# Per-token expert gated mixing followed by a scaled SwiGLU MLP block

A Trainium2 kernel in raw Bass, and a series of changes to it. Each change is traced through the code, then its result is given.

The kernel sorts 2048 tokens by expert into 19 padded tiles, gathers each tile's rows, normalizes them and runs two products against that expert's context, with a gated residual update between gather and store. A second phase normalizes the stored rows in four blocks of four tiles and runs a gate, up and down MLP over eleven chunks. Operands are split into high and low float32r halves: the scalar engine writes the high half, the vector engine the low half, and the tensor engine sums several passes in PSUM. A flag computed on the device decides whether the passes over the low weight halves are needed. The engines run separate instruction streams, ordered only by semaphores that count finished steps, such as `y_done`, `hlo_ready`, `xt_done` and `rows_ready`.

## The inputs

The reference program's inputs, by name, type and shape:

~~~text
x: float32 [4, 512, 512]
itok_BxS_13_99985: int32 [4, 512]
ctx_2048: float32 [4, 512, 512]
g_xattn: float32 [1]
g_ffn: float32 [1]
L0_ffn_gate_w: float32 [1408, 512]
L0_ffn_up_w: float32 [1408, 512]
L0_ffn_down_w: float32 [512, 1408]
L0_ffn_gate_s: float32 [1408]
L0_ffn_up_s: float32 [1408]
L0_ffn_down_s: float32 [512]
~~~

## The kernel

This version passes the check below. Parts that the changes do not touch are left out, as marked.

~~~python
from contextlib import ExitStack
import concourse.bass as bass
from concourse import mybir
from concourse.bass import ds
F32 = mybir.dt.float32
F32R = mybir.dt.float32r
FP16 = mybir.dt.float16
I32 = mybir.dt.int32
U32 = mybir.dt.uint32
ALU = mybir.AluOpType
ACT = mybir.ActivationFunctionType
AX = mybir.AxisListType.X
P = 128
TOKENS = 2048
D = 512
KC = D // P
EXPERTS = 4
VOCAB = 25000
PER_EXPERT = VOCAB // EXPERTS
TILES = TOKENS // P
STEPS = TILES + EXPERTS - 1
CT = TOKENS // P
INTER = 1408
IC = INTER // P
BLOCK = 4
BLOCKS = TILES // BLOCK
PIECE = INTER // 2
PIECES = 2 * KC * 2
RING = 6
ROWS = 8
RAWS = 4
EPS = 1e-5
LO_BITS = (1 << 12) - 1
PASSES = [(0, 0), (1, 0), (0, 1)]
CTX_WORDS = EXPERTS * KC * 2 * D
XBUF_WORDS = BLOCK * 2 * D
PREP_AT = {5: 0, 6: 1, 7: 2, 8: 3}
def ring_slot(k):
    return (k + 4) % RING
def row_slot(b, t):
    return (RING + BLOCK * b + t) % ROWS
def build(nc, x, ids, ctxT, g_x, g_f, guT, dwT, gate_s, up_s, down_s, out):
    scratch = nc.dram_tensor("x1_rows", [2 * TOKENS + STEPS * P, D], F32).ap()
# ... lines 44 to 47 left out
    with ExitStack() as ctx:
        def sb(name, shape, dt):
            return ctx.enter_context(nc.sbuf_tensor(name, shape, dt))
        def psum(name):
            return ctx.enter_context(nc.psum_tensor(name, [P, D], F32))
        def sem(name):
            return ctx.enter_context(nc.semaphore(name))
# ... lines 55 to 93 left out
        def rt(name, shape, dt):
            count = 1
            for n in shape[1:]:
                count *= n
            at = route_at[0]
            route_at[0] = (at + count * (2 if dt == FP16 else 4) + 31) // 32 * 32
            assert route_at[0] <= wgu_base + wgu_bytes - ctx_in_bytes
            return nc.alloc_sbuf_tensor_at(name, shape, dt, offset=at)
# ... lines 102 to 133 left out
        table = rt("table", [P, 3, STEPS], F32)
        empty = rt("empty", [P, 2, STEPS], F32)
        owner = rt("owner", [1, 4, STEPS], F32)
        bank = [psum(f"bank{n}") for n in range(8)]
        z_ps, y_ps, g_ps, u_ps = bank[0], bank[1], bank[0], bank[1]
        acc_ps = bank[2:6]
        xt_ps, ht_ps = bank[6], bank[7]
        def hslot(c):
            return hp[2 if c == IC - 1 else c % 2]
        def xbuf(b):
            base = CTX_WORDS - XBUF_WORDS * (b % 2)
            return work[:, ds(base, XBUF_WORDS)]
        def xpart(b, u, s):
            base = CTX_WORDS - XBUF_WORDS * (b % 2)
            return work[:, ds(base + (2 * u + s) * D, D)]
        def hpart(s, last=False):
            if last:
                return hp[0][:, s, :]
            return work[:, CTX_WORDS + (2 + s) * D:CTX_WORDS + (3 + s) * D]
        def ctx_w(e, c, s):
            return work[:, ds(e * (KC * 2 * D) + (c * 2 + s) * D, D)]
        def down_w(c, s):
            return work[:, (c * 2 + s) * D:(c * 2 + s + 1) * D]
        names = """ids_in small_in consts route_pe route_sb route_step tables_ready
            piece_landed piece_hi piece_lo down_hi down_lo x_landed stored rows_a rows_b
            bn_parts bn_mv var_ready rstd_ready xn_ready xt_done xhi_ready xlo_ready
            z_done y_done silu_ready h_ready ht_done hhi_ready hlo_ready u_done d_done rows_ready
            scaled gates_ready dsb_ready ctx_hi ctx_lo out_stored index_now held
            check_landed bits_done sums_done loose_step loose_ready loose_counted flag_ready
            acc_done oidx_ready table_loaded""".split()
        S = {n: sem(n) for n in names}
# ... lines 165 to 167 left out
        def hold(eng):
            eng.sem_inc(S["held"])
        block = ctx.enter_context(nc.Block())
        @block.sync
        def _(sp):
# ... lines 173 to 181 left out
            def piece_at(q):
                return sp.snap(q % RAWS), sp.snap(q // 2), sp.snap(q % 2), sp.snap(q - RAWS + 1), sp.snap(16 * q)
            def piece(at, row, half_):
                sp.dma_start(raw[:, ds(at, 1), :], gu_v[:, ds(row, 1), ds(half_, 1), :])\
                  .then_inc(S["piece_landed"], 16)
# ... lines 187 to 190 left out
            def check_row(c):
                sp.dma_start(checked[:, ds(c % 2, 1), :], dw_v[ds(c, 1)].bitcast(I32)
                             .rearrange("c p h -> p c h")).then_inc(S["check_landed"], 16)
# ... lines 194 to 196 left out
            def next_piece(q):
                *at, split, all_before = piece_at(q)
                sp.wait_ge(S["piece_landed"], all_before)
                hold(sp)
                sp.wait_ge(S["piece_lo"], split)
                hold(sp)
                piece(*at)
# ... lines 204 to 213 left out
            def load_rows(b):
                for half_, landed in enumerate((S["rows_a"], S["rows_b"])):
                    t = BLOCK * b + 2 * half_
                    at = row_slot(b, 2 * half_)
                    sp.dma_start(rows[:, at:at + 2, :], x1_v[:, t:t + 2, :]).then_inc(landed, 16)
                    if b == 0 and half_ == 0:
                        sp.wait_ge(S["stored"], 16 * 16)
# ... lines 221 to 236 left out
        def _(pool):
            pool.memset(half[:, :], -0.5).then_inc(S["consts"], 1)
            pool.memset(ident[:, :], 0.0).then_inc(S["consts"], 1)
            pool.memset(ones16[:, :], 1.0).then_inc(S["consts"], 1)
# ... lines 241 to 255 left out
            def gather(at, index):
                pool.indirect_dma_start(
                    rows[:, at, :], None, x, bass.IndirectOffsetOnAxis(ap=index, axis=0))\
                    .then_inc(S["x_landed"], 16)
            def store(at, index):
                pool.indirect_dma_start(
                    scratch, bass.IndirectOffsetOnAxis(ap=index, axis=0), rows[:, at, :], None)\
                    .then_inc(S["stored"], 16)
            def inverse_std(m):
                pool.wait_ge(S["var_ready"], m + 1)
                pool.tensor_tensor(rstd[:, 0:1], ve[:, 0:1], half[:, :], ALU.pow)\
                    .then_inc(S["rstd_ready"], 1)
            def first_inverse_std(t):
                pool.wait_ge(S["var_ready"], STEPS + t + 2)
                pool.tensor_tensor(rstd[:, 1 + t:3 + t], ve[:, 1 + t:3 + t],
                                   half[:, :].to_broadcast([P, 2]), ALU.pow).then_inc(S["rstd_ready"], 2)
            pool.wait_ge(S["tables_ready"], 1)
            for k in range(5):
# ... lines 274 to 281 left out
            gather(ring_slot(5), gidx[:, 5:6])
            pool.wait_ge(S["rows_ready"], 1)
            store(ring_slot(0), sidx[:, 0:1])
            with pool.Fori(0, 2) as i:
                for j in range(RING):
# ... lines 287 to 294 left out
                    gather(ring_slot(2 + j + 4), inow[:, 0:1])
                    pool.wait_ge(S["rows_ready"], k)
                    hold(pool)
                    store(ring_slot(2 + j - 1), inow[:, 1:2])
            for k in range(14, STEPS + 1):
# ... lines 300 to 307 left out
                pool.wait_ge(S["stored"], 16 * (k - 1))
                pool.wait_ge(S["rows_ready"], k)
                store(ring_slot(k - 1), sidx[:, k - 1:k])
            pool.wait_ge(S["oidx_ready"], 1)
            for b in range(BLOCKS):
# ... lines 313 to 315 left out
                for u in range(BLOCK):
                    n, t = BLOCK * b + u, (u + 2) % BLOCK
                    pool.wait_ge(S["rows_ready"], STEPS + n + 1)
                    if b + 1 < BLOCKS:
                        if n:
                            pool.wait_ge(S["out_stored"], 16 * n)
                        done = S["out_stored"]
                    else:
                        done = last_stored[t]
                    pool.indirect_dma_start(
                        out, bass.IndirectOffsetOnAxis(ap=oidx[:, BLOCK * b + t:BLOCK * b + t + 1], axis=0),
                        rows[:, row_slot(b, t), :], None).then_inc(done, 16)
        @block.scalar
        def _(act):
            act.wait_ge(S["consts"], 1)
            act.activation(gg[:, 0:1], half[:, :], ACT.Silu).then_inc(S["table_loaded"], 1)
            for e in range(EXPERTS):
                act.wait_ge(ctx_landed[e], 16)
                for c in range(KC):
                    act.activation(ctx_w(e, c, 0), ctx_in[:, e, c, :], ACT.Copy).then_inc(S["ctx_hi"], 1)
            act.wait_ge(S["small_in"], 16 * 5)
            act.activation(tg[:, :], gg[:, :], ACT.Tanh).then_inc(S["gates_ready"], 1)
            def x_hi(m, b, u, turned=xt_ps):
                act.wait_ge(S["xt_done"], m + 1)
                act.activation(xpart(b, u, 0), turned[:, :], ACT.Copy).then_inc(S["xhi_ready"], 1)
            def h_hi(k, last=False):
                act.wait_ge(S["ht_done"], k + 1)
                act.activation(hpart(0, last), ht_ps[:, :], ACT.Copy).then_inc(S["hhi_ready"], 1)
            def silu(k):
                act.wait_ge(S["z_done"], k + 1)
                act.activation(sh[:, :], z_ps[:, :], ACT.Silu).then_inc(S["silu_ready"], 1)
            def piece_hi(q):
                act.wait_ge(S["piece_landed"], 16 * (q + 1))
                act.activation(wgu[:, ds(q // 2, 1), 0, ds(q % 2 * PIECE, PIECE)],
                               raw[:, ds(q % RAWS, 1), :], ACT.Copy).then_inc(S["piece_hi"], 1)
            def piece_sum(q):
                act.wait_ge(S["piece_lo"], q + 1)
                act.activation(junk[:, :], wgu[:, ds(q // 2, 1), 1, ds(q % 2 * PIECE, PIECE)].bitcast(F32),
                               ACT.Abs, accum_out=lo_sums[:, ds(q, 1)]).then_inc(S["sums_done"], 1)
            x_hi(0, 0, 0)
            silu(0)
            x_hi(1, 0, 0)
            with act.Fori(1, PIECES + 1) as k:
                h_hi(k - 1)
                piece_hi(k - 1)
                silu(k)
                x_hi(k + 1, 0, 0)
                piece_sum(k - 1)
            h_hi(16)
            silu(17)
            x_hi(18, 0, 0)
            h_hi(17)
            x_hi(19, 0, 2, bank[2])
            x_hi(20, 0, 3, bank[3])
            silu(18)
            x_hi(21, 0, 0, bank[4])
            act.wait_ge(S["y_done"], STEPS - 1)
            x_hi(22, 0, 1, bank[5])
            h_hi(18, last=True)
            def down_hi(c):
                act.wait_ge(down_landed[c % 4], 16 * (c // 4 + 1))
                act.activation(down_w(c, 0), rows[:, 2 + c % 4, :], ACT.Copy).then_inc(S["down_hi"], 1)
            def chunk(b, c):
                n = STEPS + IC * b + c
                act.wait_ge(S["z_done"], n + 1)
                act.wait_ge(S["hlo_ready"], n)
                act.activation(sh[:, :], g_ps[:, :], ACT.Silu, scale=gs[:, 0, c:c + 1])\
                   .then_inc(S["silu_ready"], 1)
                act.wait_ge(S["h_ready"], n + 1)
                act.activation(hslot(c)[:, 0, :], sh[:, :], ACT.Copy).then_inc(S["hhi_ready"], 1)
            def mlp_block(b, first=False, last=False):
                for c in range(IC):
                    chunk(b, c)
                    if first:
                        for d in range(3 * c, min(3 * c + 3, IC)):
                            down_hi(d)
                    if c - 1 in PREP_AT and not last:
                        t = PREP_AT[c - 1]
                        x_hi(STEPS + BLOCK * (b + 1) + t, b + 1, (t + 2) % BLOCK)
            mlp_block(0, first=True)
            with act.Fori(1, BLOCKS - 1) as b:
                mlp_block(b)
            mlp_block(BLOCKS - 1, last=True)
        @block.vector
        def _(dve):
            steps = [0]
            def then(ins):
                steps[0] += 1
                ins.then_inc(S["route_step"], 1)
                dve.wait_ge(S["route_step"], steps[0])
# ... lines 406 to 410 left out
            for e in range(1, EXPERTS):
                ins = dve.tensor_scalar(at_least[:, e, :], ids_f[:, :], float(PER_EXPERT * e), None,
                                        ALU.is_ge)
            then(ins)
            then(dve.tensor_tensor(of[:, :, :], at_least[:, 0:EXPERTS, :], at_least[:, 1:EXPERTS + 1, :],
                                   ALU.subtract))
            dve.tensor_tensor_scan(seen[:, :, :].rearrange("p e c -> p (e c)"), ones_f[:, :],
                                   of[:, :, :].rearrange("p e c -> p (e c)"), 0.0, ALU.mult, ALU.add)
# ... lines 419 to 436 left out
            def by_token(a):
                return a[:, :].unsqueeze(2).to_broadcast([P, EXPERTS, CT])
# ... lines 439 to 451 left out
            def per(a, n):
                return a.unsqueeze(2).to_broadcast([P, CT, n])
            def across(n):
                return iota_p[:, 0:n].unsqueeze(1).to_broadcast([P, CT, n])
# ... lines 456 to 461 left out
            dve.tensor_scalar(owner[:, 0, :], tile_at[:, :], pad_end[0:1, 0:1], None, ALU.is_ge)
            then(dve.tensor_scalar(owner[:, 1, :], tile_at[:, :], pad_end[0:1, 1:2], None, ALU.is_ge))
            then(dve.tensor_tensor(owner[:, 0, :], owner[:, 0, :], owner[:, 1, :], ALU.add))
            then(dve.scalar_tensor_tensor(out=owner[:, 2, :], in0=tile_at[:, :],
                                          scalar=pad_end[0:1, 2:3], in1=owner[:, 0, :],
                                          op0=ALU.is_ge, op1=ALU.add))
            then(dve.tensor_scalar(owner[:, 3, :], tile_at[:, :], pad_end[0:1, 3:4], None, ALU.is_ge))
            dve.tensor_copy(tiles[:, :, :], owner[:, 2:4, :])
            dve.wait_ge(S["route_pe"], 2)
            then(dve.tensor_copy(table[:, :, :].rearrange("p a k -> p (a k)"), bank[3][:, 0:3 * STEPS]))
            dve.tensor_copy(gidx[:, :], table[:, 1, :])
            then(dve.tensor_scalar(empty[:, 0, :], table[:, 0, :], -1.0, 1.0, ALU.mult, ALU.add))
            then(dve.tensor_tensor(empty[:, 1, :], empty[:, 0, :], dump[:, :], ALU.mult))
            dve.tensor_tensor(sidx[:, :], empty[:, 1, :], table[:, 2, :], ALU.add)\
               .then_inc(S["tables_ready"], 1)
            dve.memset(low_bits, 0).then_inc(S["bits_done"], 1)
            def ctx_lo(n):
                dve.wait_ge(S["ctx_hi"], n + 1)
                dve.tensor_tensor(ctx_w(n // KC, n % KC, 1), ctx_in[:, n // KC, n % KC, :],
                                  ctx_w(n // KC, n % KC, 0).bitcast(F32), ALU.subtract)\
                   .then_inc(S["ctx_lo"], 1)
            def stats(m, at):
                dve.bn_stats(bn[:, 0, :], rows[:, ds(at, 1), :]).then_inc(S["bn_parts"], 1)
                dve.wait_ge(S["bn_parts"], m + 1)
                hold(dve)
                dve.bn_aggr(mv[:, 0, :], bn[:, 0, :]).then_inc(S["bn_mv"], 1)
                dve.wait_ge(S["bn_mv"], m + 1)
                dve.tensor_scalar(ve[:, 0:1], mv[:, 0, 1:2], EPS, None, ALU.add)\
                   .then_inc(S["var_ready"], 1)
            def norm(m, at):
                dve.wait_ge(S["rstd_ready"], m + 1)
                dve.wait_ge(S["xt_done"], m) if not isinstance(m, int) or m else None
                dve.tensor_scalar(xn[:, :], rows[:, ds(at, 1), :], mv[:, 0, 0:1], rstd[:, 0:1],
                                  ALU.subtract, ALU.mult).then_inc(S["xn_ready"], 1)
            def first_stats(t):
                m = STEPS + t
                for i in range(2):
                    dve.bn_stats(bn[:, i, :], rows[:, row_slot(0, t + i), :]).then_inc(S["bn_parts"], 1)
                for i in range(2):
                    dve.wait_ge(S["bn_parts"], m + i + 1)
                    dve.bn_aggr(mv[:, 1 + t + i, :], bn[:, i, :]).then_inc(S["bn_mv"], 1)
                dve.wait_ge(S["bn_mv"], m + 2)
                dve.tensor_scalar(ve[:, 1 + t:3 + t], mv[:, 1 + t:3 + t, 1], EPS, None, ALU.add)\
                   .then_inc(S["var_ready"], 2)
            def first_norm(t):
                m = STEPS + t
                dve.wait_ge(S["rstd_ready"], m + 1)
                if t:
                    dve.wait_ge(S["xt_done"], m - 1)
                dve.tensor_scalar((tmp, xn)[t % 2][:, :], rows[:, row_slot(0, t), :],
                                  mv[:, 1 + t, 0:1], rstd[:, 1 + t:2 + t],
                                  ALU.subtract, ALU.mult).then_inc(S["xn_ready"], 1)
            def x_lo(m, b, u, turned=xt_ps):
                dve.wait_ge(S["xhi_ready"], m + 1)
                dve.tensor_tensor(xpart(b, u, 1), turned[:, :], xpart(b, u, 0).bitcast(F32), ALU.subtract)\
                   .then_inc(S["xlo_ready"], 1)
            def landed(k):
                dve.wait_ge(S["x_landed"], 16 * (k + 1))
            def hidden(k):
                dve.wait_ge(S["silu_ready"], k + 1)
                dve.tensor_tensor(sh[:, :], z_ps[:, :], sh[:, :], ALU.mult).then_inc(S["h_ready"], 1)
            def h_lo(k, last=False):
                dve.wait_ge(S["hhi_ready"], k + 1)
                dve.tensor_tensor(hpart(1, last), ht_ps[:, :], hpart(0, last).bitcast(F32), ALU.subtract)\
                   .then_inc(S["hlo_ready"], 1)
            def update(k):
                at = ring_slot(k)
                dve.wait_ge(S["y_done"], k + 1)
                dve.scalar_tensor_tensor(out=rows[:, ds(at, 1), :], in0=y_ps[:, :].unsqueeze(1),
                                         scalar=tg[:, 0:1], in1=rows[:, ds(at, 1), :],
                                         op0=ALU.mult, op1=ALU.add).then_inc(S["rows_ready"], 1)
            def piece_lo(q):
                dve.wait_ge(S["piece_hi"], q + 1)
                at = ds(q % 2 * PIECE, PIECE)
                dve.tensor_tensor(wgu[:, ds(q // 2, 1), 1, at], raw[:, ds(q % RAWS, 1), :],
                                  wgu[:, ds(q // 2, 1), 0, at].bitcast(F32), ALU.subtract)\
                   .then_inc(S["piece_lo"], 1)
            def check(c):
                dve.wait_ge(S["check_landed"], 16 * (c + 1))
                dve.wait_ge(S["bits_done"], c + 1)
                dve.scalar_tensor_tensor(out=low_bits.unsqueeze(1), in0=checked[:, ds(c % 2, 1), :],
                                         scalar=LO_BITS, in1=low_bits.unsqueeze(1),
                                         op0=ALU.bitwise_and, op1=ALU.bitwise_or)\
                   .then_inc(S["bits_done"], 1)
            def step(k):
                h_lo(k - 1)
                norm(k + 1, ring_slot(k + 1))
                landed(k + 2)
                stats(k + 2, ring_slot(k + 2))
                piece_lo(k - 1)
                hidden(k)
                x_lo(k + 1, 0, 0)
                update(k - 1)
            for n in range(5):
                ctx_lo(n)
# ... lines 557 to 560 left out
            for n in range(6, 9):
                ctx_lo(n)
            x_lo(0, 0, 0)
            for n in range(9, EXPERTS * KC):
                ctx_lo(n)
# ... lines 566 to 573 left out
            dve.tensor_tensor(is_high2[:, :, :], is_high2[:, :, :], per(token[:, :], TILES), ALU.mult)\
               .then_inc(S["route_sb"], 1)
            hidden(0)
            x_lo(1, 0, 0)
            dve.wait_ge(S["gates_ready"], 1)
            dve.tensor_scalar(dsb[:, :], dsb[:, :], tg[:, 1:2], None, ALU.mult).then_inc(S["dsb_ready"], 1)
            dve.wait_ge(S["route_pe"], 3)
            dve.tensor_copy(oidx[:, :], bank[4][:, 0:TILES]).then_inc(S["oidx_ready"], 1)
            with dve.Fori(1, IC + 1) as k:
                step(k)
                check(k - 1)
            dve.wait_ge(S["bits_done"], IC + 1)
            dve.tensor_reduce(loose[:, 1:2], low_bits, AX, ALU.max).then_inc(S["loose_step"], 1)
            with dve.Fori(IC + 1, PIECES + 1) as k:
                step(k)
            h_lo(16)
            norm(18, ring_slot(18))
            dve.wait_ge(S["rows_a"], 16)
            first_stats(0)
            hidden(17)
            x_lo(18, 0, 0)
            dve.wait_ge(S["loose_step"], 1)
            first_norm(0)
            first_norm(1)
            dve.wait_ge(S["sums_done"], PIECES)
            dve.tensor_reduce(loose[:, 0:1], lo_sums[:, :], AX, ALU.add).then_inc(S["loose_step"], 1)
            update(16)
            dve.wait_ge(S["loose_step"], 2)
            dve.tensor_tensor(loose[:, 2:3], loose[:, 0:1], loose[:, 1:2], ALU.add)\
               .then_inc(S["loose_step"], 1)
            h_lo(17)
            dve.wait_ge(S["loose_step"], 3)
            dve.tensor_scalar(loose[:, 3:4], loose[:, 2:3], 0.0, None, ALU.not_equal)\
               .then_inc(S["loose_ready"], 1)
            x_lo(19, 0, 2, bank[2])
            dve.wait_ge(S["rows_b"], 16)
            first_stats(2)
            x_lo(20, 0, 3, bank[3])
            first_norm(2)
            first_norm(3)
            hidden(18)
            dve.wait_ge(S["loose_counted"], 1)
            dve.tensor_scalar(flag[:, :], ht_ps[0:1, 0:1], 0.0, None, ALU.is_lt)\
               .then_inc(S["flag_ready"], 1)
            x_lo(21, 0, 0, bank[4])
            x_lo(22, 0, 1, bank[5])
            update(17)
            h_lo(18, last=True)
            update(18)
            def down_lo(c):
                dve.wait_ge(S["down_hi"], c + 1)
                dve.tensor_tensor(down_w(c, 1), rows[:, 2 + c % 4, :], down_w(c, 0).bitcast(F32),
                                  ALU.subtract).then_inc(S["down_lo"], 1)
            def chunk(b, c):
                n = STEPS + IC * b + c
                dve.wait_ge(S["silu_ready"], n + 1)
                dve.wait_ge(S["u_done"], n - STEPS + 1)
                dve.scalar_tensor_tensor(out=sh[:, :], in0=u_ps[:, :], scalar=gs[:, 1, c:c + 1],
                                         in1=sh[:, :], op0=ALU.mult, op1=ALU.mult)\
                   .then_inc(S["h_ready"], 1)
                dve.wait_ge(S["hhi_ready"], n + 1)
                dve.tensor_tensor(hslot(c)[:, 1, :], sh[:, :],
                                  hslot(c)[:, 0, :].bitcast(F32), ALU.subtract)\
                   .then_inc(S["hlo_ready"], 1)
            def prepare(b, t):
                m = STEPS + BLOCK * b + t
                at = row_slot(b, t)
                if t == 0:
                    dve.wait_ge(S["rows_a"], 16 * (b + 1))
                if t == 2:
                    dve.wait_ge(S["rows_b"], 16 * (b + 1))
                stats(m, at)
                norm(m, at)
            def scale(b, u):
                n = BLOCK * b + u
                buf = (tmp, xn)[u % 2]
                dve.wait_ge(S["acc_done"], n + 1)
                if u >= 2:
                    dve.wait_ge(S["rows_ready"], STEPS + n - 1)
                dve.tensor_tensor(buf[:, :].unsqueeze(1), acc_ps[u][:, :].unsqueeze(1),
                                  dsb[:, :].unsqueeze(1), ALU.mult).then_inc(S["scaled"], 1)
            def add(b, u):
                at = row_slot(b, (u + 2) % BLOCK)
                dve.wait_ge(S["scaled"], BLOCK * (b + 1) + u + 1)
                dve.tensor_tensor(rows[:, ds(at, 1), :], rows[:, ds(at, 1), :],
                                  (tmp, xn)[u % 2][:, :].unsqueeze(1), ALU.add)\
                   .then_inc(S["rows_ready"], 1)
            def finish(b):
                dve.wait_ge(S["rows_ready"], STEPS + BLOCK * b)
                for u in range(0, BLOCK, 2):
                    scale(b, u)
                    scale(b, u + 1)
                    add(b, u)
                    add(b, u + 1)
            def mlp_block(b, first=False, last=False):
                for c in range(IC):
                    chunk(b, c)
# ... lines 671 to 673 left out
                    if c == 0 and not first:
                        dve.wait_ge(S["xt_done"], STEPS + BLOCK * (b + 1))
                        finish(b - 1)
                    if c - 1 in PREP_AT and not last:
                        t = PREP_AT[c - 1]
                        x_lo(STEPS + BLOCK * (b + 1) + t, b + 1, (t + 2) % BLOCK)
                    if c in PREP_AT and not last:
                        if PREP_AT[c] == 0:
                            dve.wait_ge(S["rows_ready"], STEPS + BLOCK * b)
                        prepare(b + 1, PREP_AT[c])
            dve.sem_inc(S["scaled"], BLOCK)
            mlp_block(0, first=True)
            with dve.Fori(1, BLOCKS - 1) as b:
                mlp_block(b)
            mlp_block(BLOCKS - 1, last=True)
            finish(BLOCKS - 1)
        @block.tensor
        def _(pe):
            pe.wait_ge(S["consts"], 9)
            pe.wait_ge(S["route_sb"], 1)
            pe.matmul(bank[2][:, 0:EXPERTS], tri[:, :], here16[:, :], start=True, stop=True)
            pe.matmul(bank[2][:, EXPERTS:2 * EXPERTS], ones16[:, :], here16[:, :], start=True, stop=True)\
              .then_inc(S["route_pe"], 1)
            pe.wait_ge(S["route_sb"], 2)
            for c in range(CT):
                mm = pe.matmul(bank[3][:, 0:3 * STEPS], is_low[0][:, c, :],
                               is_high[:, c, :, :].rearrange("p a k -> p (a k)"),
                               start=c == 0, stop=c == CT - 1)
            mm.then_inc(S["route_pe"], 1)
            def first_turn_x(t):
                pe.wait_ge(S["xn_ready"], STEPS + t + 1)
                for c in range(KC):
                    mm = pe.transpose(bank[2 + t][:, c * P:(c + 1) * P],
                                      (tmp, xn)[t % 2][:, c * P:(c + 1) * P], ident[:, :])
                mm.then_inc(S["xt_done"], 1)
            def turn_x(m):
                pe.wait_ge(S["xn_ready"], m + 1)
                if not isinstance(m, int) or m:
                    pe.wait_ge(S["xlo_ready"], m)
                for c in range(KC):
                    mm = pe.transpose(xt_ps[:, c * P:(c + 1) * P], xn[:, c * P:(c + 1) * P], ident[:, :])
                mm.then_inc(S["xt_done"], 1)
            def expert_product(out_ps, part, e):
                last = len(PASSES) * KC - 1
                for n in range(last + 1):
                    (s, w), c = PASSES[n // KC], n % KC
                    mm = pe.matmul(out_ps[:, :], part(s)[:, c * P:(c + 1) * P], ctx_w(e, c, w),
                                   start=n == 0, stop=n == last)
                return mm
            def expert(k):
                return pe.value_load(tiles[0:1, 0, ds(k, 1)], min_val=0, max_val=EXPERTS - 1)
            def first_product(k):
                expert_product(z_ps, lambda s: xpart(0, 0, s), expert(k)).then_inc(S["z_done"], 1)
            def turn_h(k):
                pe.wait_ge(S["h_ready"], k + 1)
                for c in range(KC):
                    mm = pe.transpose(ht_ps[:, c * P:(c + 1) * P], sh[:, c * P:(c + 1) * P], ident[:, :])
                mm.then_inc(S["ht_done"], 1)
            def second_product(k, tiles_done=1):
                expert_product(y_ps, lambda s: hpart(s, last=isinstance(k, int) and k == STEPS - 1),
                               expert(k)).then_inc(S["y_done"], tiles_done)
            def before_first(k):
                pe.wait_ge(S["xlo_ready"], k + 1)
            def before_second(k):
                pe.wait_ge(S["hlo_ready"], k + 1)
                if not isinstance(k, int) or k:
                    pe.wait_ge(S["rows_ready"], k)
            turn_x(0)
            pe.wait_ge(S["tables_ready"], 1)
            pe.wait_ge(S["ctx_lo"], EXPERTS * KC)
            before_first(0)
            first_product(0)
            turn_x(1)
            pe.wait_ge(S["route_sb"], 3)
            for c in range(CT):
                mm = pe.matmul(bank[4][:, 0:TILES], is_low[1][:, c, :], is_high2[:, c, :],
                               start=c == 0, stop=c == CT - 1)
            mm.then_inc(S["route_pe"], 1)
            turn_h(0)
            with pe.Fori(1, PIECES + 1) as k:
                before_first(k)
                first_product(k)
                turn_x(k + 1)
                before_second(k - 1)
                second_product(k - 1)
                turn_h(k)
            before_first(17)
            first_product(17)
            turn_x(18)
            before_second(16)
            second_product(16)
            turn_h(17)
            first_turn_x(0)
            first_turn_x(1)
            before_first(18)
            def last_tiles(empty):
                if empty:
                    pe.sem_inc(S["z_done"], 1)
                else:
                    first_product(18)
                before_second(17)
                pe.wait_ge(S["loose_ready"], 1)
                pe.matmul(ht_ps[0:1, 0:1], loose[:, 3:4], half[:, :], start=True, stop=True)\
                  .then_inc(S["loose_counted"], 1)
                second_product(17, 2 if empty else 1)
                first_turn_x(2)
                first_turn_x(3)
                pe.wait_ge(S["flag_ready"], 1)
                turn_h(18)
                if not empty:
                    before_second(18)
                    second_product(18)
            no_18 = pe.value_load(tiles[0:1, 1, STEPS - 1:STEPS], min_val=0, max_val=1)
            with pe.If(no_18 > 0):
                last_tiles(empty=True)
            with pe.Else():
                last_tiles(empty=False)
            def inner_product(out_ps, b, row, c, passes):
                last = len(passes) * KC - 1
                for n in range(last + 1):
                    (w, s), h = passes[n // KC], n % KC
                    moving = xbuf(b).rearrange("p (u s h j) -> p s h u j", u=BLOCK, s=2, h=KC)[:, s, h]
                    mm = pe.matmul(out_ps[:, :], wgu[:, row + h, w, c * P:(c + 1) * P], moving,
                                   start=n == 0, stop=n == last)
                return mm
            def down_product(b, c, passes):
                pe.wait_ge(S["hlo_ready"], STEPS + IC * b + c + 1)
                pe.wait_ge(S["down_lo"], c + 1)
                for u in range(BLOCK):
                    if c == 0:
                        pe.wait_ge(S["scaled"], BLOCK * b + u + 1)
                    for n, (w, s) in enumerate(passes):
                        mm = pe.matmul(acc_ps[u][:, :], hslot(c)[:, s, u * P:(u + 1) * P],
                                       down_w(c, w), start=c == 0 and n == 0,
                                       stop=c == IC - 1 and n == len(passes) - 1)
                    if c == IC - 1:
                        mm.then_inc(S["acc_done"], 1)
            def second_mlp(passes):
                with pe.Fori(0, BLOCKS) as b:
                    pe.wait_ge(S["xlo_ready"], STEPS + BLOCK * (b + 1))
                    for c in range(IC):
                        n = STEPS + IC * b + c
                        pe.wait_ge(S["silu_ready"], n)
                        inner_product(g_ps, b, 0, c, passes).then_inc(S["z_done"], 1)
                        if c == 0:
                            pe.wait_ge(S["rows_ready"], STEPS)
                        pe.wait_ge(S["h_ready"], n)
                        inner_product(u_ps, b, KC, c, passes).then_inc(S["u_done"], 1)
                        if c - 1 in PREP_AT:
                            with pe.If(b < BLOCKS - 1):
                                turn_x(STEPS + BLOCK * (b + 1) + PREP_AT[c - 1])
                        if c:
                            down_product(b, c - 1, passes)
                        else:
                            with pe.If(b > 0):
                                down_product(b - 1, IC - 1, passes)
                down_product(BLOCKS - 1, IC - 1, passes)
            pe.wait_ge(S["flag_ready"], 1)
            has_lo = pe.value_load(flag[0:1, 0:1], min_val=0, max_val=1)
            with pe.If(has_lo > 0):
                second_mlp([(0, 0), (1, 0), (0, 1)])
            with pe.Else():
                second_mlp([(0, 0), (0, 1)])
def kernel(x, itok_BxS_13_99985, ctx_2048, g_xattn, g_ffn, L0_ffn_gate_w, L0_ffn_up_w,
           L0_ffn_down_w, L0_ffn_gate_s, L0_ffn_up_s, L0_ffn_down_s):
    import numpy as np
    import concourse.bacc as bacc
    from concourse.bass_utils import run_bass_kernel_spmd
    x, ids, ctx, gate, up, down = (np.asarray(a) for a in (
        x, itok_BxS_13_99985, ctx_2048, L0_ffn_gate_w, L0_ffn_up_w, L0_ffn_down_w))
# ... lines 844 to 854 left out
    }
    nc = bacc.Bacc("TRN2", target_bir_lowering=False, num_devices=1)
    args = [nc.dram_tensor(n, a.shape, mybir.dt.from_np(a.dtype), kind="ExternalInput").ap()
            for n, a in arrays.items()]
    out = nc.dram_tensor("out", (TOKENS, D), F32, kind="ExternalOutput").ap()
    build(nc, *args, out)
    r = run_bass_kernel_spmd(nc, [arrays], core_ids=[0])
    return r.results[0]["out"].reshape(4, TOKENS // 4, D)
~~~

## The check

Each version is built for the chip and then run in the instruction-level simulator with its race detector on. The run must end, and the outputs must be finite and agree with the reference within bounds. A version can fail by a data race (a PSUM bank conflict among them), a semaphore race, a deadlock, NaN or inf, wrong values, a read of memory that it has not written, or a refusal by the build. The simulator fills memory that was never written with NaN and refuses most reads of bytes that still belong to an earlier tile.

## Change 1, to the kernel above

~~~diff
--- before.py
+++ after.py
@@ -146,9 +146,7 @@
         def xpart(b, u, s):
             base = CTX_WORDS - XBUF_WORDS * (b % 2)
             return work[:, ds(base + (2 * u + s) * D, D)]
-        def hpart(s, last=False):
-            if last:
-                return hp[0][:, s, :]
+        def hpart(s):
             return work[:, CTX_WORDS + (2 + s) * D:CTX_WORDS + (3 + s) * D]
         def ctx_w(e, c, s):
             return work[:, ds(e * (KC * 2 * D) + (c * 2 + s) * D, D)]
@@ -338,9 +336,9 @@
             def x_hi(m, b, u, turned=xt_ps):
                 act.wait_ge(S["xt_done"], m + 1)
                 act.activation(xpart(b, u, 0), turned[:, :], ACT.Copy).then_inc(S["xhi_ready"], 1)
-            def h_hi(k, last=False):
+            def h_hi(k):
                 act.wait_ge(S["ht_done"], k + 1)
-                act.activation(hpart(0, last), ht_ps[:, :], ACT.Copy).then_inc(S["hhi_ready"], 1)
+                act.activation(hpart(0), ht_ps[:, :], ACT.Copy).then_inc(S["hhi_ready"], 1)
             def silu(k):
                 act.wait_ge(S["z_done"], k + 1)
                 act.activation(sh[:, :], z_ps[:, :], ACT.Silu).then_inc(S["silu_ready"], 1)
@@ -368,10 +366,11 @@
             x_hi(19, 0, 2, bank[2])
             x_hi(20, 0, 3, bank[3])
             silu(18)
+            h_hi(18)
             x_hi(21, 0, 0, bank[4])
-            act.wait_ge(S["y_done"], STEPS - 1)
+            act.wait_ge(S["hlo_ready"], STEPS)
+            act.wait_ge(S["y_done"], STEPS)
             x_hi(22, 0, 1, bank[5])
-            h_hi(18, last=True)
             def down_hi(c):
                 act.wait_ge(down_landed[c % 4], 16 * (c // 4 + 1))
                 act.activation(down_w(c, 0), rows[:, 2 + c % 4, :], ACT.Copy).then_inc(S["down_hi"], 1)
@@ -520,9 +519,9 @@
             def hidden(k):
                 dve.wait_ge(S["silu_ready"], k + 1)
                 dve.tensor_tensor(sh[:, :], z_ps[:, :], sh[:, :], ALU.mult).then_inc(S["h_ready"], 1)
-            def h_lo(k, last=False):
+            def h_lo(k):
                 dve.wait_ge(S["hhi_ready"], k + 1)
-                dve.tensor_tensor(hpart(1, last), ht_ps[:, :], hpart(0, last).bitcast(F32), ALU.subtract)\
+                dve.tensor_tensor(hpart(1), ht_ps[:, :], hpart(0).bitcast(F32), ALU.subtract)\
                    .then_inc(S["hlo_ready"], 1)
             def update(k):
                 at = ring_slot(k)
@@ -609,16 +608,16 @@
             dve.wait_ge(S["rows_b"], 16)
             first_stats(2)
             x_lo(20, 0, 3, bank[3])
+            hidden(18)
             first_norm(2)
             first_norm(3)
-            hidden(18)
+            x_lo(21, 0, 0, bank[4])
+            h_lo(18)
             dve.wait_ge(S["loose_counted"], 1)
-            dve.tensor_scalar(flag[:, :], ht_ps[0:1, 0:1], 0.0, None, ALU.is_lt)\
+            dve.tensor_scalar(flag[:, :], z_ps[0:1, 0:1], 0.0, None, ALU.is_lt)\
                .then_inc(S["flag_ready"], 1)
-            x_lo(21, 0, 0, bank[4])
+            update(17)
             x_lo(22, 0, 1, bank[5])
-            update(17)
-            h_lo(18, last=True)
             update(18)
             def down_lo(c):
                 dve.wait_ge(S["down_hi"], c + 1)
@@ -730,8 +729,7 @@
                     mm = pe.transpose(ht_ps[:, c * P:(c + 1) * P], sh[:, c * P:(c + 1) * P], ident[:, :])
                 mm.then_inc(S["ht_done"], 1)
             def second_product(k, tiles_done=1):
-                expert_product(y_ps, lambda s: hpart(s, last=isinstance(k, int) and k == STEPS - 1),
-                               expert(k)).then_inc(S["y_done"], tiles_done)
+                expert_product(y_ps, hpart, expert(k)).then_inc(S["y_done"], tiles_done)
             def before_first(k):
                 pe.wait_ge(S["xlo_ready"], k + 1)
             def before_second(k):
@@ -772,14 +770,13 @@
                 else:
                     first_product(18)
                 before_second(17)
+                second_product(17, 2 if empty else 1)
+                turn_h(18)
                 pe.wait_ge(S["loose_ready"], 1)
-                pe.matmul(ht_ps[0:1, 0:1], loose[:, 3:4], half[:, :], start=True, stop=True)\
+                pe.matmul(z_ps[0:1, 0:1], loose[:, 3:4], half[:, :], start=True, stop=True)\
                   .then_inc(S["loose_counted"], 1)
-                second_product(17, 2 if empty else 1)
                 first_turn_x(2)
                 first_turn_x(3)
-                pe.wait_ge(S["flag_ready"], 1)
-                turn_h(18)
                 if not empty:
                     before_second(18)
                     second_product(18)
~~~

The change keeps step 18's hidden halves in `hpart` instead of `hp[0]`, moves the loose-count matmul from `ht_ps` to `z_ps`, and reorders the last tile's work on three engines. Two things are to be checked: whether `x_hi(22, 0, 1)` overwrites `hpart` only after `h_lo(18)` and every second product have read it, and whether the reordered waits around `turn_h(18)`, `h_lo(18)` and `loose_counted` form no cycle.

`hpart(s)` begins at word `CTX_WORDS + (2 + s) * D`, 17408 or 17920, which is also `xpart(0, 1, s)`. `h_lo` runs for steps 0 to 18, so `act.wait_ge(S["hlo_ready"], STEPS)` needs `h_lo(18)`, which waited for `h_hi(18)`. `y_done` reaches 19 with `second_product(18)`, or on the empty branch with the double increment of `second_product(17, 2 if empty else 1)`, after which no product reads `hpart`. `x_hi(22, 0, 1, bank[5])` stands behind both waits. `h_hi(18)` needs `turn_h(18)`, issued behind `second_product(17)`; the Trainium skill's page "TensorE: Matmul & The Clock Gate" says matmuls complete in program order.

`turn_h(18)` needs `hidden(18)`, whose `silu(18)` needs the 19th `z_done`, raised ahead of `before_second(17)`. Both readers of `z_ps` thus precede the loose matmul. `loose_ready` is raised ahead of `hidden(18)`. Tile 21's `x_lo`, `h_lo(18)` and the flag need `first_turn_x(2)`, `turn_h(18)` and that matmul, none of which waits for the flag. `update(17)` then releases `before_second(18)`, so no circle closes.

Verdict: it passes the check.

Result: the version passed the check.

## Change 2, on top of change 1

~~~diff
--- before.py
+++ after.py
@@ -368,7 +368,6 @@
             silu(18)
             h_hi(18)
             x_hi(21, 0, 0, bank[4])
-            act.wait_ge(S["hlo_ready"], STEPS)
             act.wait_ge(S["y_done"], STEPS)
             x_hi(22, 0, 1, bank[5])
             def down_hi(c):
@@ -505,8 +504,7 @@
             def first_norm(t):
                 m = STEPS + t
                 dve.wait_ge(S["rstd_ready"], m + 1)
-                if t:
-                    dve.wait_ge(S["xt_done"], m - 1)
+                dve.wait_ge(S["xt_done"], m if t == 1 else m - 1)
                 dve.tensor_scalar((tmp, xn)[t % 2][:, :], rows[:, row_slot(0, t), :],
                                   mv[:, 1 + t, 0:1], rstd[:, 1 + t:2 + t],
                                   ALU.subtract, ALU.mult).then_inc(S["xn_ready"], 1)
@@ -611,14 +609,14 @@
             hidden(18)
             first_norm(2)
             first_norm(3)
-            x_lo(21, 0, 0, bank[4])
-            h_lo(18)
             dve.wait_ge(S["loose_counted"], 1)
-            dve.tensor_scalar(flag[:, :], z_ps[0:1, 0:1], 0.0, None, ALU.is_lt)\
+            dve.tensor_scalar(flag[:, :], bank[5][0:1, 0:1], 0.0, None, ALU.is_lt)\
                .then_inc(S["flag_ready"], 1)
             update(17)
+            h_lo(18)
+            x_lo(21, 0, 0, bank[4])
+            update(18)
             x_lo(22, 0, 1, bank[5])
-            update(18)
             def down_lo(c):
                 dve.wait_ge(S["down_hi"], c + 1)
                 dve.tensor_tensor(down_w(c, 1), rows[:, 2 + c % 4, :], down_w(c, 0).bitcast(F32),
@@ -728,14 +726,20 @@
                 for c in range(KC):
                     mm = pe.transpose(ht_ps[:, c * P:(c + 1) * P], sh[:, c * P:(c + 1) * P], ident[:, :])
                 mm.then_inc(S["ht_done"], 1)
-            def second_product(k, tiles_done=1):
-                expert_product(y_ps, hpart, expert(k)).then_inc(S["y_done"], tiles_done)
+            def second_product(k):
+                expert_product(y_ps, hpart, expert(k)).then_inc(S["y_done"], 1)
             def before_first(k):
                 pe.wait_ge(S["xlo_ready"], k + 1)
             def before_second(k):
                 pe.wait_ge(S["hlo_ready"], k + 1)
                 if not isinstance(k, int) or k:
                     pe.wait_ge(S["rows_ready"], k)
+            def unless_empty(k, product, done):
+                empty = pe.value_load(tiles[0:1, 1, k:k + 1], min_val=0, max_val=1)
+                with pe.If(empty < 1):
+                    product(k)
+                with pe.Else():
+                    pe.sem_inc(S[done], 1)
             turn_x(0)
             pe.wait_ge(S["tables_ready"], 1)
             pe.wait_ge(S["ctx_lo"], EXPERTS * KC)
@@ -764,27 +768,18 @@
             first_turn_x(0)
             first_turn_x(1)
             before_first(18)
-            def last_tiles(empty):
-                if empty:
-                    pe.sem_inc(S["z_done"], 1)
-                else:
-                    first_product(18)
-                before_second(17)
-                second_product(17, 2 if empty else 1)
-                turn_h(18)
-                pe.wait_ge(S["loose_ready"], 1)
-                pe.matmul(z_ps[0:1, 0:1], loose[:, 3:4], half[:, :], start=True, stop=True)\
-                  .then_inc(S["loose_counted"], 1)
-                first_turn_x(2)
-                first_turn_x(3)
-                if not empty:
-                    before_second(18)
-                    second_product(18)
-            no_18 = pe.value_load(tiles[0:1, 1, STEPS - 1:STEPS], min_val=0, max_val=1)
-            with pe.If(no_18 > 0):
-                last_tiles(empty=True)
-            with pe.Else():
-                last_tiles(empty=False)
+            unless_empty(18, first_product, "z_done")
+            pe.wait_ge(S["loose_ready"], 1)
+            pe.matmul(bank[5][0:1, 0:1], loose[:, 3:4], half[:, :], start=True, stop=True)\
+              .then_inc(S["loose_counted"], 1)
+            before_second(17)
+            second_product(17)
+            turn_h(18)
+            first_turn_x(2)
+            pe.wait_ge(S["flag_ready"], 1)
+            first_turn_x(3)
+            before_second(18)
+            unless_empty(18, second_product, "y_done")
             def inner_product(out_ps, b, row, c, passes):
                 last = len(passes) * KC - 1
                 for n in range(last + 1):
@@ -812,8 +807,6 @@
                         n = STEPS + IC * b + c
                         pe.wait_ge(S["silu_ready"], n)
                         inner_product(g_ps, b, 0, c, passes).then_inc(S["z_done"], 1)
-                        if c == 0:
-                            pe.wait_ge(S["rows_ready"], STEPS)
                         pe.wait_ge(S["h_ready"], n)
                         inner_product(u_ps, b, KC, c, passes).then_inc(S["u_done"], 1)
                         if c - 1 in PREP_AT:
@@ -825,7 +818,7 @@
                             with pe.If(b > 0):
                                 down_product(b - 1, IC - 1, passes)
                 down_product(BLOCKS - 1, IC - 1, passes)
-            pe.wait_ge(S["flag_ready"], 1)
+            pe.wait_ge(S["rows_ready"], STEPS)
             has_lo = pe.value_load(flag[0:1, 0:1], min_val=0, max_val=1)
             with pe.If(has_lo > 0):
                 second_mlp([(0, 0), (1, 0), (0, 1)])
~~~

The change branches per product through `unless_empty`, moves the loose count to `bank[5]`, reorders the tail, and drops, hoists or alters several waits. Two things are to be checked: whether `y_done` reaches `STEPS`, on either branch, only after `h_lo(18)` and the second products have finished with `hpart`, and whether `flag` is read from `bank[5]` before `first_turn_x(3)` overwrites it, without a cycle of waits.

`second_product(0)` to `second_product(17)` raise `y_done` to 18. The 19th increment comes from `unless_empty(18, second_product, "y_done")`, by the product's last matmul or by `pe.sem_inc`. Both branches follow `before_second(18)`, which waits for `hlo_ready` at 19, raised by `h_lo(18)`, and for `rows_ready` at 18, raised by `update(17)` after `y_done` reached 18. At 19, therefore, `h_lo(18)` and every second product are finished with `hpart`.

The loose matmul writes `bank[5]`, the flag reads it after `loose_counted`, and `first_turn_x(3)` stands behind `pe.wait_ge(S["flag_ready"], 1)`. Before the flag, the vector engine needs `silu(18)` and `xt_done` at 20 and 21, all served by tensor work issued ahead of that matmul. `first_norm(1)` waits for 20, from `first_turn_x(0)`, which itself waits only for the `xn_ready` of `first_norm(0)`.

After the flag, `update(17)`, `h_lo(18)` and tile 21's `x_lo` need `second_product(17)`, `turn_h(18)` and `first_turn_x(2)`, all ahead of the flag wait. The hoisted `rows_ready` wait at 19 puts `update(18)` before any write of `u_ps`.

Verdict: it passes the check.

Result: the version passed the check.

## Change 3, on top of change 1

~~~diff
--- before.py
+++ after.py
@@ -825,7 +825,7 @@
                             with pe.If(b > 0):
                                 down_product(b - 1, IC - 1, passes)
                 down_product(BLOCKS - 1, IC - 1, passes)
-            pe.wait_ge(S["flag_ready"], 1)
+            pe.wait_ge(S["rows_ready"], STEPS)
             has_lo = pe.value_load(flag[0:1, 0:1], min_val=0, max_val=1)
             with pe.If(has_lo > 0):
                 second_mlp([(0, 0), (1, 0), (0, 1)])
~~~

The change makes the tensor engine wait for `rows_ready` at `STEPS`, instead of `flag_ready`, before it loads `flag`. Two things are to be checked: whether `rows_ready` at `STEPS` implies that the `flag` write and its read of `z_ps` have completed, and whether `update(18)` can reach that count without anything the tensor engine issues after the wait.

The vector engine issues the flag's `tensor_scalar`, then `update(17)`, `x_lo(22, 0, 1, bank[5])` and `update(18)`. `update` runs for steps 0 to 18 and adds one to `rows_ready` each time, so 19 is the increment attached to `update(18)`. The Trainium skill's page "PSUM — Partial Sum Buffer" calls the VectorE queue strict FIFO and says that an increment attached to an engine instruction fires on its completion. The one-element flag instruction is three vector instructions ahead of that increment, so its read of `z_ps` and its write of `flag` are done when `pe.value_load(flag[0:1, 0:1], ...)` runs.

`update(18)` waits for `y_done` at 19, raised inside `last_tiles` by `second_product(17, 2)` or `second_product(18)`. Ahead of it, `x_lo(22, ...)` needs `x_hi(22, ...)`, which needs `xt_done` at 23 from `first_turn_x(3)`, `hlo_ready` at 19 and `y_done` at 19. `h_lo(18)` needs `turn_h(18)`. All of this tensor work is issued in `last_tiles`, ahead of the new wait, so the count is reached without the tensor engine passing it.

Verdict: it passes the check.

Result: the version passed the check.

## Change 4, on top of change 2

~~~diff
--- before.py
+++ after.py
@@ -504,7 +504,8 @@
             def first_norm(t):
                 m = STEPS + t
                 dve.wait_ge(S["rstd_ready"], m + 1)
-                dve.wait_ge(S["xt_done"], m if t == 1 else m - 1)
+                if t:
+                    dve.wait_ge(S["xt_done"], m - 1)
                 dve.tensor_scalar((tmp, xn)[t % 2][:, :], rows[:, row_slot(0, t), :],
                                   mv[:, 1 + t, 0:1], rstd[:, 1 + t:2 + t],
                                   ALU.subtract, ALU.mult).then_inc(S["xn_ready"], 1)
~~~

The change restores the earlier wait in `first_norm`: none for tile 0, and `xt_done` at `m - 1` for the other tiles. Two things are to be checked: whether `xt_done` at `m - 1` shows that `turn_x(18)` has finished reading `xn` before `first_norm(1)` writes it, and whether `first_norm(0)` may write `tmp` with no wait on `xt_done`.

`turn_x` runs for steps 0 to 18 and adds one to `xt_done` on the last of its four transposes, giving 19. For tile 1, `m` is 20, so the threshold is 19, the increment of `turn_x(18)`. `turn_x(18)` is the last transpose call that reads the `xn` of step 18, and matmuls complete in program order, so all four reads are over when `first_norm(1)` writes `xn`.

`first_norm(0)` writes `tmp`. The transposes counted by the first 19 `xt_done` increments read `xn`, not `tmp`. The first transpose of `tmp` is `first_turn_x(0)`, which waits for `xn_ready` at 20, the increment that `first_norm(0)` itself raises. Tile 2 writes `tmp` again behind `xt_done` at 20, which is `first_turn_x(0)`. Tile 3 writes `xn` behind 21, which is `first_turn_x(1)`. Every overwrite thus follows the transposes of the contents it replaces, and a lower threshold adds no wait that could close a circle.

Verdict: it passes the check.

Result: the version passed the check.

## Change 5, on top of change 2

~~~diff
--- before.py
+++ after.py
@@ -818,7 +818,7 @@
                             with pe.If(b > 0):
                                 down_product(b - 1, IC - 1, passes)
                 down_product(BLOCKS - 1, IC - 1, passes)
-            pe.wait_ge(S["rows_ready"], STEPS)
+            pe.wait_ge(S["flag_ready"], 1)
             has_lo = pe.value_load(flag[0:1, 0:1], min_val=0, max_val=1)
             with pe.If(has_lo > 0):
                 second_mlp([(0, 0), (1, 0), (0, 1)])
~~~

The change makes the tensor engine wait for `flag_ready`, instead of `rows_ready` at `STEPS`, before it loads `flag` and enters `second_mlp`. Two things are to be checked: whether `update(18)` has finished reading `y_ps` before `inner_product` writes the same bank as `u_ps`, and whether the remaining waits order `hidden(18)`'s read of `z_ps` before `inner_product` writes `g_ps`.

`update(18)` reads `y_ps`, which is `bank[1]` and also `u_ps`. On the vector engine it is followed by `x_lo(22, 0, 1, bank[5])`. `x_lo` runs for 0 to 22, so that call raises `xlo_ready` to 23. In `second_mlp`, block 0 begins with `pe.wait_ge(S["xlo_ready"], STEPS + BLOCK * (b + 1))`, that is 23, ahead of both products. The Trainium skill's page "PSUM — Partial Sum Buffer" calls the VectorE queue strict FIFO, so the completed `x_lo(22, ...)` has `update(18)` in front of it, and its read of the bank is over. Both calls need `y_done` at 19 and `xt_done` at 23 or less, raised by tensor work issued ahead of the flag load.

`hidden(18)` reads `z_ps`, which is `g_ps`, and raises `h_ready` to 19. `turn_h(18)` waits for 19 on the tensor queue, long before `second_mlp`. `silu(18)`, the other reader, is covered by `pe.wait_ge(S["silu_ready"], n)` with `n` at 19. `flag` itself is covered directly by `flag_ready`, so both banks and the flag are ordered.

Verdict: it passes the check.

Result: the version passed the check.

## Change 6, to the kernel above

~~~diff
--- before.py
+++ after.py
@@ -609,16 +609,16 @@
             dve.wait_ge(S["rows_b"], 16)
             first_stats(2)
             x_lo(20, 0, 3, bank[3])
+            hidden(18)
             first_norm(2)
             first_norm(3)
-            hidden(18)
+            x_lo(21, 0, 0, bank[4])
+            h_lo(18)
             dve.wait_ge(S["loose_counted"], 1)
-            dve.tensor_scalar(flag[:, :], ht_ps[0:1, 0:1], 0.0, None, ALU.is_lt)\
+            dve.tensor_scalar(flag[:, :], z_ps[0:1, 0:1], 0.0, None, ALU.is_lt)\
                .then_inc(S["flag_ready"], 1)
-            x_lo(21, 0, 0, bank[4])
+            update(17)
             x_lo(22, 0, 1, bank[5])
-            update(17)
-            h_lo(18, last=True)
             update(18)
             def down_lo(c):
                 dve.wait_ge(S["down_hi"], c + 1)
~~~

The change reorders the vector engine's last-tile work, reads the flag from `z_ps`, and calls `h_lo(18)` without `last=True`; the other engines are unchanged. Two things are to be checked: whether `h_lo(18)` can get `hhi_ready` before `flag_ready` is raised, given that `turn_h(18)` waits on `flag_ready`, and whether the flag and `h_lo(18)` read the buffers that the loose-count matmul and `h_hi(18)` write.

The vector engine now issues `h_lo(18)` ahead of the flag's `tensor_scalar`. `h_lo(18)` waits for `hhi_ready` at 19, and `h_hi(0)` to `h_hi(17)` have given 18. The scalar engine reaches `h_hi(18, last=True)`, since `y_done` is at least 18 and `first_turn_x(3)` brings `xt_done` to 23. There it waits for `ht_done` at 19, and the transposes up to `turn_h(17)` have given 18.

On the tensor engine `turn_h(18)` stands behind `pe.wait_ge(S["flag_ready"], 1)`. `flag_ready` is 0, and its only increment is on the flag instruction, queued behind `h_lo(18)`. Vector waits for scalar, scalar for tensor, tensor for vector, and none of these three counts can move.

For the buffers, the loose matmul writes `ht_ps[0:1, 0:1]` while the flag reads `z_ps[0:1, 0:1]`. `h_hi(18, last=True)` writes `hp[0]` while `h_lo(18)` reads `hpart(0)` and writes `hpart(1)`. These mismatches are a second fault, but both instructions lie at or behind the blocked wait, so the deadlock comes first.

Verdict: it deadlocks.

Result: the version deadlocked.

~~~text
DeadlockException: Deadlock detected!
simulate(): machine quiescent with 11 timeline(s) still parked — deadlock:
  Core 0: DVE waits for ACT, ACT waits for PE, PE waits for DVE.
  The program has branches, so an instruction said to be still to come may never run.
  Core 0: DVE is stuck at I-1456 (TensorTensor, kernel.py:525): hhi_ready (Sem129) is 18 and must be >= 19. ACT I-764 (Activation, kernel.py:343) would add 1, but ACT is stuck at it; 33 more instructions would add to it.
  Core 0: ACT is stuck at I-764 (Activation, kernel.py:343): ht_done (Sem128) is 18 and must be >= 19. PE I-2605 (Matmult, kernel.py:730) would add 1, but comes 4 instructions after I-2601, where PE is stuck; 1 more instruction would add to it.
[cut]
~~~
